# A change to a kernel

A Trainium2 kernel in raw Bass. Each change is traced through the code before it is run; then its result is given, and at the end why.

## The inputs

From the reference program:

~~~python
kernel_name = 'mk_flamingo_gated_d1_seqx_r4_7cdfb2'
~~~

The reference program's inputs, by name, type and shape:

~~~text
x: float32 [8, 512, 256]
ctx_512: float32 [8, 512, 128]
g_xattn: float32 [1]
g_ffn: float32 [1]
L0_xattn_Wq: float32 [256, 1024]
L0_xattn_Wk: float32 [128, 1024]
L0_xattn_Wv: float32 [128, 1024]
L0_xattn_Wo: float32 [1024, 256]
L0_xattn_bo: float32 [256]
L0_ffn_gate_w: float32 [8, 256]
L0_ffn_expert_w: float32 [8, 256, 256]
L0_ffn_expert_b: float32 [8, 256]
~~~

## The kernel

This version passes the check below. Parts that the changes do not touch are left out, as marked.

~~~python
import math
from contextlib import ExitStack
import concourse.bass as bass
from concourse import mybir
F32 = mybir.dt.float32
F32R = mybir.dt.float32r
F16 = mybir.dt.float16
ALU = mybir.AluOpType
ACT = mybir.ActivationFunctionType
AX = mybir.AxisListType
P = 128
BATCHES, TOKENS, DIM = 8, 512, 256
CTX, HEADS, HEAD = 128, 16, 64
INNER = HEADS * HEAD
EXPERTS = 8
TT = TOKENS // P
LC = DIM // P
PAIRS = HEADS // 2
HALVES = INNER // 512
EC = EXPERTS * DIM // 512
GROUP = 2
EPS = 1e-5
SCALE = HEAD ** -0.5
WIDE = 64 + EXPERTS
P_SHIFT = 7 * math.log(2.0)
V_RANGE = 30000.0
W_RANGE = 2.0 ** 14
X_SCALE = 2.0 ** 10
Q_SCALE = 2.0 ** -14
ROUNDS = PAIRS // GROUP
MT = TT // 2
HH = HEADS // HALVES
PRO, FIRST, LOOP, LAST, EPI = "pro", "first", "loop", "last", "epi"
PE_ORDER = {
# ... lines 35 to 67 left out
ACT_ORDER = {
# ... lines 69 to 90 left out
DVE_ORDER = {
# ... lines 92 to 133 left out
POOL_ORDER = {
# ... lines 135 to 150 left out
VALUES_BACK, LOW_BACK, EXP_BACK, COPY_BACK = 6, 1, 0, 0
MAXIMUM_BACK, NORMALISE_BACK = 0, 3
PF_SLOTS, P_SLOTS, PT_SLOTS = 3, 4, 8
UNITS = PAIRS * TT
LOOPED = 3
SLOTS = 3
LATE = 12
def job_of(token):
    kind = token.rstrip("0123456789,")
    return (kind,) + tuple(int(n) for n in token[len(kind):].split(",") if n)
def summing(name):
    return name[0] in ("bias", "pair", "expert")
NO_JOBS = ("scores", "values", "pj", "lsum")
PLACED = {kind: [job_of(token) for row in rows for token in row.split() if token not in NO_JOBS]
          for kind, rows in PE_ORDER.items()}
NEXT_JOBS = [("xt", 0), ("xt", 1), ("bound",), ("q", 0), ("k", 0), ("q", 1), ("k", 1)]
LATE_JOBS = [("ot", PAIRS - 2), ("ot", PAIRS - 1)] + [("wo", ROUNDS - 1, j) for j in range(MT)]
GATE_STEPS = 18
ROUTED = [0, 6, 12, GATE_STEPS]
POOL_PARTS = {kind: [part for row in rows for part in row.split()] for kind, rows in POOL_ORDER.items()}
HOLDS = {kind: {int(part[-1]): parts[:n].count("low") - LOW_BACK for n, part in enumerate(parts)
                if part.startswith("hold")} for kind, parts in POOL_PARTS.items()}
LAST_EXPERTS = [("expert", t, e) for t in range(TT) for e in range(EC)]
DELAYED = [('pair', 0, 0), ('pair', 1, 6), ('pair', 0, 1), ('pair', 0, 2), ('pair', 1, 3)]
LAST_JOBS = (DELAYED[:3] + [("x2t", 0), ("x2t", 1)] + DELAYED[3:] + [("logits",)] + LAST_EXPERTS[:TT] + [("gates",)] + LAST_EXPERTS[TT:-3]
             + [("bias", 0), ("bias", 1)] + LAST_EXPERTS[-3:])
PRO_JOBS = 5
NEXT_X2T = [name for name in LAST_JOBS if name[0] == "x2t"][0]
ON_PE = UNITS - 2
BUSY_PRO = {("xt", 0): 15, ("bound",): 10, ("q", 0): 3}
BUSY_EPI = {NEXT_X2T: 2}
JOBS = {PRO: NEXT_JOBS, EPI: LATE_JOBS + LAST_JOBS}
JOBS.update(PLACED)
SPLIT = ("q", "k", "v", "xt", "ot", "x2t")
DEFERRED = NEXT_JOBS[PRO_JOBS:]
HI = {kind: [n for n in names if n[0] in SPLIT] for kind, names in JOBS.items()}
BANKS = 3
EXTRA_BANKS = 4
class Iteration:
    def __init__(self, kind, b, turn):
        self.kind, self.b, self.turn = kind, b, turn
    def slot(self, p):
        return (PAIRS * self.turn + p) % SLOTS
    def ring(self, p, t, n):
        return (PAIRS * TT * self.turn + p * TT + t) % n
    def pair_slot(self, name):
        return self.slot(name[1] + (PAIRS if self.kind != PRO and name in NEXT_JOBS else 0))
    def batch(self, name):
        return self.b + (1 if self.kind != PRO and name in NEXT_JOBS else 0)
    def keys_done(self, lists, p):
        if p >= 2:
            return self.last_done(lists, ("q", p), ("k", p))
        before = lists[PRO if self.kind == FIRST else FIRST if self.b == 1 else LOOP]
        return self.start(lists) - (len(before) - 1 - max(before.index(("q", p)), before.index(("k", p))))
    def start(self, lists):
        n = {kind: len(names) for kind, names in lists.items()}
        return {PRO: 0, FIRST: n[PRO], LOOP: (self.b - 1) * n[LOOP] + (n[PRO] + n[FIRST]),
                LAST: n[PRO] + n[FIRST] + (BATCHES - 2) * n[LOOP],
                EPI: n[PRO] + n[FIRST] + (BATCHES - 2) * n[LOOP] + n[LAST]}[self.kind]
    def done(self, lists, name):
        return self.start(lists) + (lists[self.kind].index(name) + 1)
    def last_done(self, lists, *names):
        return self.start(lists) + (max(lists[self.kind].index(name) for name in names) + 1)
    def bank(self, name):
        start, after = self.start(JOBS), self.after_loop(name)
        if after is None:
            return (start + JOBS[self.kind].index(name)) % BANKS
        return (after + BANKS) % (BANKS + EXTRA_BANKS)
    def after_loop(self, name):
        if self.kind != EPI:
            return None
        n = JOBS[EPI].index(name) - JOBS[EPI].index(DELAYED[0])
        return n if n >= 0 else None
    def summed_before(self, name):
        summed = [m for m in JOBS[self.kind] if summing(m) and m not in DELAYED]
        n = summed.index(name)
        return summed[n - 1] if n else None
    def pair_before(self, name):
        summed = [m for m in JOBS[self.kind] if m[0] in ("bias", "pair") and m[1] == name[1]]
        n = summed.index(name)
        return summed[n - 1] if n else None
    def pairs_done(self, name):
        pairs = [m for m in JOBS[self.kind] if m[0] == "pair"]
        return (self.b - 1) * len([m for m in JOBS[LOOP] if m[0] == "pair"]) + (pairs.index(name) + 1)
    def free_wait(self, name):
        n, after = self.done(JOBS, name), self.after_loop(name)
        if after is None:
            return n
        reused = n - EXTRA_BANKS
        return reused if after < EXTRA_BANKS else max(reused, n - after + BANKS - 1)
def build(nc, x, kv_t, g_xattn, g_ffn, wq, wk, wv, wo, bo, gate_t, expert_t, expert_b, out):
# ... lines 242 to 245 left out
    with ctx:
        def sb(name, shape, dt=F32):
            return ctx.enter_context(nc.sbuf_tensor(name, shape, dt))
        def bank(name):
            return ctx.enter_context(nc.psum_tensor(name, [P, 512], F32))
        def banks(name):
            return ctx.enter_context(nc.psum_tensor(name, [P, 2, 512], F32))
        def sem(name):
            return ctx.enter_context(nc.semaphore(name))
# ... lines 255 to 289 left out
        x2 = sb("x2", [P, TT, DIM])
        xn = sb("xn", [P, TT, DIM])
# ... lines 292 to 295 left out
        QH = sb("QH", [P, SLOTS, TOKENS], F16)
        QL = sb("QL", [P, SLOTS, TOKENS], F16)
        KH = sb("KH", [P, SLOTS, TOKENS], F16)
        KL = sb("KL", [P, SLOTS, TOKENS], F16)
# ... lines 300 to 302 left out
        o_n = sb("o_n", [P, 2, TT, P])
# ... lines 304 to 332 left out
        comb = m2
# ... lines 334 to 342 left out
        ST = [banks("ST0"), banks("ST1")]
        MB = [bank(f"MB{n}") for n in range(BANKS)]
        PV = bank("PV")
        sums_q, sums_c, sums_late, sums_w = PV[:, 496:498], PV[:, 498:500], PV[:, 500:507], PV[:, 508:510]
        SHARED = MB + [ST[n][:, i, :] for n in range(2) for i in range(2)]
# ... lines 348 to 370 left out
        job_ready, job_hi, job_free = sem("job_ready"), sem("job_hi"), sem("job_free")
        max_done, shift_ready = sem("max_done"), sem("shift_ready")
        st_ready, st_free = sem("st_ready"), sem("st_free")
        tail_turned, tail_hi, tail_lo = sem("tail_turned"), sem("tail_hi"), sem("tail_lo")
        p_hi, p_lo = sem("p_hi"), sem("p_lo")
        hi_turned = [sem(f"hi_turned{t}") for t in range(TT)]
        lo_turned = [sem(f"lo_turned{t}") for t in range(TT)]
        pv_ready, den_ready, o_ready = sem("pv_ready"), sem("den_ready"), sem("o_ready")
        lg_sum, lg_max, lg_exp, comb_ready = sem("lg_sum"), sem("lg_max"), sem("lg_exp"), sem("comb_ready")
        gate_step, sum_step, pair_half = sem("gate_step"), sem("sum_step"), sem("pair_half")
        y_out = sem("y_out")
        block = ctx.enter_context(nc.Block())
        def unit_count(b, p, t):
            return b * (PAIRS * TT) + (p * TT + t + 1)
        def pair_count(b, p):
            return b * PAIRS + (p + 1)
        def head_count(b, h):
            return b * HEADS + (h + 1)
        def turned_by_pe(it, m, part):
            return pt_s[:, it.ring(*divmod(m, TT), PT_SLOTS), part, :, :, :].rearrange("p h k q -> p h (k q)")
        def values_bank(it, m):
            if it.kind == LAST and m // 2 == ON_PE // 2 - 1:
                return SHARED[Iteration(EPI, BATCHES, BATCHES % LOOPED).bank(LATE_JOBS[2])]
            return PV
        def pair_rows(i):
            return slice(HEAD * i, HEAD * i + HEAD)
# ... lines 397 to 401 left out
        CONST_POOL = EXPERTS + 11
        CONST_DVE = 2
        def run(row, before=None, after=None):
            def turn(it):
                if before:
                    before(it)
                for n in range(UNITS):
                    row(it, n)
                if after:
                    after(it)
            turn(Iteration(FIRST, 0, 0))
            for b in range(1, BATCHES - 1):
                turn(Iteration(LOOP, b, b % LOOPED))
            turn(Iteration(LAST, BATCHES - 1, (BATCHES - 1) % LOOPED))
        @block.sync
        def _(sp):
            sp.dma_start(xin[:, 0:2, :], x_v[:, 0:2, :]).then_inc(x_half, 16)
            sp.dma_start(xin[:, 2:TT, :], x_v[:, 2:TT, :]).then_inc(x_in, 16)
            sp.dma_start(kvin[:, :], kv_v[:, 0, :]).then_inc(kv_in, 16)
            sp.dma_start(stage_q[:, :, early], wq_v[:, :, early]).then_inc(wq_in, 16)
            sp.dma_start(stage_q[:, :, rest], wq_v[:, :, rest]).then_inc(wq_rest_in, 16)
            sp.dma_start(stage_k[:, :], wk).then_inc(wk_in, 16)
            sp.dma_start(stage_v[:, :], wv).then_inc(wv_in, 16)
            sp.dma_start(gates[:, 0:1], g_xattn.partition_broadcast(P)).then_inc(small_in, 16)
            sp.dma_start(gates[:, 1:2], g_ffn.partition_broadcast(P)).then_inc(small_in, 16)
            sp.dma_start(bo_t[:, :], bo.partition_broadcast(P)).then_inc(small_in, 16)
            sp.wait_ge(const_pool, 1)
            for row0 in (0, 32, 64):
                sp.dma_start(eb[row0:row0 + EXPERTS, :], expert_b).then_inc(small_in, 16)
            sp.dma_start(gt_f[:, :, :], gate_t.rearrange("(c p) e -> p c e", p=P)).then_inc(small_in, 16)
            def turn_hi(it, p, t):
                n = unit_count(it.b, p, t)
                sp.wait_ge(p_hi, n)
                sp.wait_ge(pv_ready, n)
                sp.dma_start_transpose(pt_s[:, it.ring(p, t, PT_SLOTS), 0, :, :, :].rearrange("p h k q -> p (h k) q"),
                                       p_s[:, it.ring(p, t, P_SLOTS), 0, :, :].rearrange("p h k -> p (h k)"))\
                  .then_inc(hi_turned[t], 16)
            def turn_lo(it, p, t):
                sp.wait_ge(p_lo, unit_count(it.b, p, t) + PF_SLOTS)
                sp.dma_start_transpose(pt_s[:, it.ring(p, t, PT_SLOTS), 1, :, :, :].rearrange("p h k q -> p (h k) q"),
                                       p_s[:, it.ring(p, t, P_SLOTS), 1, :, :].rearrange("p h k -> p (h k)"))\
                  .then_inc(lo_turned[t], 16)
            def before(it):
                if it.kind != LAST:
                    sp.wait_ge(kmax_step, it.b + 1)
                    sp.wait_ge(kv_hi, it.b + 1)
                    sp.wait_ge(kv_lo, it.b + 1)
                    sp.dma_start(kvin[:, :], kv_v[:, bass.ds(it.b + 1, 1), :].rearrange("c a k -> c (a k)"))\
                      .then_inc(kv_in, 16)
            def row(it, n):
                if it.kind == FIRST and n == 0:
                    sp.dma_start(stage_o[:, :, :], wo.rearrange("(c p) n -> p c n", p=P)).then_inc(wo_in, 16)
                    sp.dma_start(stage_e[:, :, :], expert_t.rearrange("(c p) n -> p c n", p=P)).then_inc(ex_in, 16)
                if it.kind != LAST or n < ON_PE:
                    turn_hi(it, *divmod(n, TT))
                    turn_lo(it, *divmod(n, TT))
                if n == 9 and it.kind != LAST:
                    sp.wait_ge(ln1_done, it.b + 1)
                    sp.wait_ge(x_bias, it.b + 1)
                    sp.dma_start(xin[:, :, :], x_v[:, bass.ds(it.b * TT + TT, TT), :]).then_inc(x_in, 16)
            def after(it):
                if it.kind == LOOP:
                    store(it, [name for name in JOBS[LOOP] if summing(name)][-1], it.b - 1)
            def store(it, name, m):
                sp.wait_ge(job_free, it.done(JOBS, name) + BANKS)
                sp.dma_start(out_v[:, bass.ds(m * TT, TT), :], acc[:, :, :]).then_inc(y_out, 16)
            run(row, before=before, after=after)
            epi = Iteration(EPI, BATCHES, BATCHES % LOOPED)
            store(epi, DELAYED[-1], BATCHES - 2)
            for t in range(TT):
                sp.wait_ge(job_free, epi.last_done(JOBS, ("bias", t // 2), ("expert", t, EC - 1)) + BANKS)
                sp.dma_start(out_v[:, (BATCHES - 1) * TT + t:(BATCHES - 1) * TT + t + 1, :],
                             x2[:, t:t + 1, :]).then_inc(y_out, 16)
            sp.wait_ge(y_out, 16 * BATCHES + 16 * TT)
        @block.gpsimd
        def _(pool):
# ... lines 478 to 492 left out
            def power(n, var, rstd_done, shift_done):
                pool.wait_ge(var, n)
                pool.tensor_scalar(ve[:, :], mv[:, :, 1], EPS, X_SCALE ** -2, ALU.add, ALU.mult).then_inc(rstd_done, 1)
                pool.wait_ge(rstd_done, 3 * n - 2)
                pool.tensor_tensor(rstd[:, :], ve[:, :], minus_half[:, :], ALU.pow).then_inc(rstd_done, 1)
                pool.wait_ge(rstd_done, 3 * n - 1)
                pool.tensor_tensor(shift[:, :], mv[:, :, 0], rstd[:, :], ALU.mult).then_inc(rstd_done, 1)
                pool.wait_ge(rstd_done, 3 * n)
                pool.tensor_tensor(shift[:, :], zero[:, :], shift[:, :], ALU.subtract).then_inc(shift_done, 1)
            def normed(src, n, shift_done, done):
                pool.wait_ge(shift_done, n)
                for t in range(TT):
                    last = pool.tensor_scalar(xn[:, t, :], src[:, t, :], rstd[:, t:t + 1], shift[:, t:t + 1],
                                              ALU.mult, ALU.add)
                last.then_inc(done, 1)
            def first_norm(it):
                pool.wait_ge(job_free, it.start(JOBS) + BANKS if it.kind == FIRST else
                             it.done(JOBS, ("logits",)) + BANKS)
                normed(xin, it.b + 2, ln1_shift, ln1_done)
            def second_norm(it):
                pool.wait_ge(job_free, it.start(JOBS) + BANKS)
                normed(acc, it.b, ln2_shift, ln2_done)
            def low(it, p, u):
                pool.wait_ge(p_hi, unit_count(it.b, p, u))
                before, slot = divmod(p * TT + u - P_SLOTS, TT), it.ring(p, u, P_SLOTS)
                if it.kind != FIRST or before[0] >= 0:
                    pool.wait_ge(lo_turned[before[1]], 16 * pair_count(it.b, before[0]))
                pool.tensor_tensor(p_s[:, slot, 1, :, :], pf[:, it.ring(p, u, PF_SLOTS), :, :], p_s[:, slot, 0, :, :],
                                   ALU.subtract).then_inc(p_lo, 1)
            def scales(of):
                pool.wait_ge(scale_done, of + 1)
                pool.tensor_tensor(root[:, :], s_val[:, :], half[:, :], ALU.pow).then_inc(scale_root, 1)
                pool.wait_ge(scale_root, of + 1)
                pool.tensor_tensor(k_mul[:, of % 2:of % 2 + 1], v_mul[:, of % 2, 1:2], root[:, :], ALU.mult)\
                    .then_inc(scale_ready, 1)
                pool.tensor_scalar(q_out[:, of % 2:of % 2 + 1], root[:, :], Q_SCALE, 1.0, ALU.mult, ALU.mult)\
                    .then_inc(scale_ready, 1)
            def context_low(of):
                pool.wait_ge(kv_hi, of + 1)
                pool.wait_ge(kv_scale, of + 1)
                pool.tensor_scalar(kvin[:, :], kvin[:, :], c_mul[:, 0:1], 1.0, ALU.mult, ALU.mult).then_inc(kv_scaled, 1)
                pool.wait_ge(kv_scaled, of + 1)
                pool.tensor_tensor(kv_s[:, 1, :], kvin[:, :], kv_s[:, 0, :], ALU.subtract).then_inc(kv_lo, 1)
            def weight_low(n, w, raw, cols, of):
                pool.wait_ge(w_hi, 3 + n)
                pool.tensor_scalar(raw[:, cols], raw[:, cols], w_mul[:, of:of + 1], 1.0, ALU.mult, ALU.mult)\
                    .then_inc(w_scaled, 1)
                pool.wait_ge(w_scaled, n + 1)
                pool.tensor_tensor(w[:, 1, cols], raw[:, cols], w[:, 0, cols], ALU.subtract).then_inc(w_lo, 1)
            def residual(it):
                pool.wait_ge(x_in, 16 * it.b + 16)
                if it.kind == FIRST:
                    pool.wait_ge(const_dve, 1)
                else:
                    pool.wait_ge(job_free, it.last_done(JOBS, *LATE_JOBS[2:]) + BANKS)
                pool.tensor_tensor(x2[:, :, :], xin[:, :, :],
                                   bo_t[:, :].unsqueeze(1).broadcast_to([P, TT, DIM]), ALU.add)\
                    .then_inc(x_bias, 1)
# ... lines 551 to 556 left out
            def before(it):
                count.update(low=-LOW_BACK)
            def row(it, n):
                for part in POOL_ORDER[it.kind][n].split():
# ... lines 561 to 567 left out
                    elif part == "hold3" and it.kind != FIRST:
                        pool.wait_ge(comb_ready, it.b)
                    elif part == "residual":
                        residual(it)
# ... lines 572 to 576 left out
                        second_norm(it)
                    elif part == "norm1" and it.kind != LAST:
                        first_norm(it)
                    elif part == "context" and it.kind != LAST:
                        context_low(it.b + 1)
                    elif part == "scale" and it.kind != LAST:
                        scales(it.b + 1)
            run(row, before=before)
            power(BATCHES, ln2_var, ln2_rstd, ln2_shift)
        @block.scalar
        def _(act):
            def take_hi(it, name):
                act.wait_ge(job_ready, it.done(JOBS, name))
                m = SHARED[it.bank(name)]
                kind = name[0]
                of = it.batch(name)
                if kind == "q":
                    act.wait_ge(scale_ready, 2 * of + 2)
                    last = act.activation(QH[:, it.pair_slot(name), :], m[:, :], ACT.Copy,
                                          scale=q_out[:, of % 2:of % 2 + 1])
                elif kind == "k":
                    act.wait_ge(scale_ready, 2 * of + 2)
                    last = act.activation(KH[:, it.pair_slot(name), :], m[:, :], ACT.Copy,
                                          scale=k_mul[:, of % 2:of % 2 + 1])
                elif kind == "xt":
                    last = act.activation(xt_s[:, 0, name[1], :], m[:, :], ACT.Copy)
                elif kind == "x2t":
                    last = act.activation((xt_s if it.kind == EPI else x2t_s)[:, 0, name[1], :], m[:, :], ACT.Copy)
                elif kind == "ot":
                    last = act.activation(ot_s[:, 0, name[1] % GROUP, :], m[:, :], ACT.Copy)
                else:
                    t, g = name[1:3]
                    act.wait_ge(scale_done, it.b + 1)
                    last = act.activation(v_s[:, 0, t, g * HH:(g + 1) * HH, 0:HEAD],
                                          m[:, :].rearrange("p (h d) -> p h d", d=HEAD), ACT.Copy,
                                          scale=v_mul[:, of % 2, 0:1])
                last.then_inc(job_hi, 1)
            pro = Iteration(PRO, 0, 0)
            for name in [job for job in JOBS[PRO][:PRO_JOBS] if job in HI[PRO]]:
                take_hi(pro, name)
                if name == ("xt", LC - 1):
# ... lines 618 to 621 left out
                    act.wait_ge(kv_scale, 1)
                    act.activation(kv_s[:, 0, :], kvin[:, :], ACT.Copy, scale=c_mul[:, 0:1]).then_inc(kv_hi, 1)
                    act.wait_ge(w_scale, 1)
                    act.activation(wk_s[:, 0, early], stage_k[:, early], ACT.Copy, scale=w_mul[:, 1:2])\
                       .then_inc(w_hi, 1)
                    act.activation(wk_s[:, 0, rest], stage_k[:, rest], ACT.Copy, scale=w_mul[:, 1:2])\
                       .then_inc(w_hi, 1)
                    act.activation(wv_s[:, 0, :], stage_v[:, :], ACT.Copy, scale=w_mul[:, 0:1]).then_inc(w_hi, 1)
                if name == ("k", 0):
                    act.activation(wq_s[:, 0, :, rest], stage_q[:, :, rest], ACT.Copy, scale=q_mul[:, 0:1])\
# ... lines 632 to 634 left out
            def context_high(it):
                act.wait_ge(kv_in, 16 * it.b + 32)
                act.wait_ge(job_ready, it.last_done(JOBS, ("k", PAIRS - 1), ("v", TT - 1, 1)))
                act.wait_ge(kv_scale, it.b + 2)
                act.activation(kv_s[:, 0, :], kvin[:, :], ACT.Copy, scale=c_mul[:, 0:1]).then_inc(kv_hi, 1)
            count = {}
            def before(it):
                count.update(hi=0, exp=-EXP_BACK, copy=-COPY_BACK)
            def row(it, n):
                b, kind = it.b, it.kind
                for part in ACT_ORDER[kind][n].split():
# ... lines 646 to 655 left out
                    elif part == "lg":
                        act.wait_ge(late_scale, 1)
                        act.activation(gt_s[:, :, 0, :], gt_f[:, :, :], ACT.Copy, scale=late_mul[:, 2:3])\
                           .then_inc(gate_hi, 1)
                        act.activation(eb_s[:, :], eb[:, :], ACT.Copy, scale=eb_mul[0:WIDE, 0:1]).then_inc(gate_hi, 1)
                    elif part == "lh":
                        act.wait_ge(late_scale, 1)
                        raw, hi, _, of = late[at]
                        act.activation(hi, raw, ACT.Copy, scale=late_mul[:, of:of + 1]).then_inc(late_hi, 1)
                    elif part == "copy":
                        if (at >= 0 or kind != FIRST) and (kind != LAST or at < ON_PE):
# ... lines 667 to 671 left out
            def exponential(b, p, u):
                n = unit_count(b, p, u)
                act.wait_ge(shift_ready, n)
                act.wait_ge(p_lo, n)
                for i in range(2):
                    last = act.activation(pf[:, (n - 1) % PF_SLOTS, i, :], ST[u % 2][:, i, :], ACT.Exp,
                                          bias=shifts[:, u % 2, i:i + 1])
                last.then_inc(st_free, 1)
            def probabilities(it, p, u):
                act.wait_ge(st_free, unit_count(it.b, p, u) + 2)
                before = divmod(p * TT + u - P_SLOTS, TT)
                if it.kind != FIRST or before[0] >= 0:
                    act.wait_ge(hi_turned[before[1]], 16 * pair_count(it.b, before[0]))
                act.activation(p_s[:, it.ring(p, u, P_SLOTS), 0, :, :], pf[:, it.ring(p, u, PF_SLOTS), :, :], ACT.Copy).then_inc(p_hi, 1)
            def logit_exp(it):
                act.wait_ge(job_free, it.done(JOBS, ("logits",)) + BANKS)
                act.wait_ge(late_scale, 1)
                act.activation(prob[:, :, :], logit[:, :, :], ACT.Exp, scale=g_back[:, 0:1]).then_inc(lg_exp, 1)
            run(row, before=before)
            for m in range(UNITS - max(EXP_BACK, COPY_BACK), UNITS):
                if m >= UNITS - EXP_BACK:
                    exponential(BATCHES - 1, *divmod(m, TT))
                if UNITS - COPY_BACK <= m < ON_PE:
                    probabilities(Iteration(LAST, BATCHES - 1, (BATCHES - 1) % LOOPED), *divmod(m, TT))
            last_batch = Iteration(LAST, BATCHES - 1, (BATCHES - 1) % LOOPED)
            for m in range(ON_PE, UNITS):
                act.wait_ge(tail_turned, m - ON_PE + 1)
                act.wait_ge(pv_ready, unit_count(BATCHES - 1, *divmod(m, TT)))
                act.activation(turned_by_pe(last_batch, m, 0), ST[m % 2][:, :, :], ACT.Copy).then_inc(tail_hi, 1)
            for name in HI[EPI]:
                take_hi(Iteration(EPI, BATCHES, BATCHES % LOOPED), name)
            logit_exp(Iteration(EPI, BATCHES, BATCHES % LOOPED))
        @block.vector
        def _(dve):
            dve.memset(ones[:, :], 1.0).then_inc(job_free, BANKS)
            dve.memset(r1[:, :], 0.0).then_inc(st_free, 2)
            dve.memset(r2[:, :], 0.0).then_inc(p_lo, PF_SLOTS)
            dve.memset(rden[:, :], 0.0).then_inc(pv_ready, PT_SLOTS)
            dve.memset(rstd[:, :], 0.0).then_inc(o_ready, 1)
            dve.memset(p2[:, :, :], 0.0).then_inc(y_out, 16)
            def sums(src, n, tiles=range(TT)):
                for t in tiles:
                    last = dve.bn_stats(stats[:, t, :], src[:, t, :])
                if t == TT - 1:
                    last.then_inc(n, 1)
            def moments(n, count, var):
                dve.wait_ge(n, count)
                dve.memset(pause[:, :], 0.0)
                for t in range(TT):
                    last = dve.bn_aggr(mv[:, t, :], stats[:, t, :])
                last.then_inc(var, 1)
            def apply(src, rstd_done, count):
                dve.wait_ge(rstd_done, 3 * count - 1)
                for t in range(TT):
                    dve.tensor_scalar(xn[:, t, :], src[:, t, :], mv[:, t, 0:1], rstd[:, t:t + 1],
                                      ALU.subtract, ALU.mult).then_inc(tile_normed, 1)
            def bound(b):
                dve.wait_ge(kv_in, 16 * b + 16)
                dve.tensor_reduce(kmax[:, :], kvin[:, :], AX.X, ALU.max, apply_absolute_value=True)\
                   .then_inc(kmax_step, 1)
            def after_summed(it, name):
                before = it.summed_before(name)
                if before is None:
                    dve.wait_ge(comb_ready, it.b)
                else:
                    dve.wait_ge(job_free, it.done(JOBS, before) + BANKS)
            def take(it, name):
                m = SHARED[it.bank(name)]
                kind = name[0]
                if kind not in SPLIT:
                    dve.wait_ge(job_ready, it.done(JOBS, name))
                if kind == "wo":
                    _, r, j = name
                    if r == 0:
                        dve.wait_ge(x_bias, it.b + 1)
                    of = it.b
                    if r == ROUNDS - 1:
                        of = it.b - 1
                        if it.kind != EPI:
                            dve.wait_ge(y_out, 16 * it.b)
                    dst = acc if r == ROUNDS - 1 and it.kind != EPI else x2
# ... lines 753 to 762 left out
                elif kind == "logits":
                    parts_ = m[:, 0:2 * TT * EXPERTS].rearrange("p (t a e) -> p t e a", t=TT, a=2)
                    raw = m[:, 2 * TT * EXPERTS:3 * TT * EXPERTS].rearrange("p (t e) -> p t e", t=TT)
                    dve.tensor_reduce(raw, parts_, AX.X, ALU.add).then_inc(lg_sum, 1)
                    dve.wait_ge(lg_sum, it.b)
                    dve.tensor_reduce(less[:, :], raw, AX.X, ALU.max, negate=True).then_inc(lg_max, 1)
                    dve.wait_ge(lg_max, it.b)
                    last = dve.tensor_tensor(logit[:, :, :], raw, over(less), ALU.add)
                elif kind == "bias":
                    j = name[1]
                    if it.kind == EPI:
                        after_summed(it, name)
                    elif it.pair_before(name) is None:
                        dve.wait_ge(comb_ready, it.b)
                    else:
                        dve.wait_ge(job_free, it.done(JOBS, it.pair_before(name)) + BANKS)
                    y = x2 if it.kind == EPI else acc
                    last = dve.tensor_tensor(y[:, 2 * j:2 * j + 2, :], m[:, :].rearrange("p (a n) -> p a n", a=2),
                                             y[:, 2 * j:2 * j + 2, :], ALU.add)
                elif kind == "expert":
                    _, t, e = name
                    after_summed(it, name)
                    for i in range(2):
                        last = dve.scalar_tensor_tensor(x2[:, t, :], m[:, DIM * i:DIM * (i + 1)],
                                                        comb[:, t, 2 * e + i:2 * e + i + 1], x2[:, t, :],
                                                        ALU.mult, ALU.add)
                        if i == 0:
                            last.then_inc(sum_step, 1)
                            dve.wait_ge(sum_step, t * EC + e + 1)
                elif kind == "pair":
                    _, j, e = name
                    before = it.pair_before(name) if it.kind != EPI else JOBS[EPI][JOBS[EPI].index(name) - 1]
                    if before is None:
                        dve.wait_ge(comb_ready, it.b)
                    elif before[0] == "pair" and it.kind != EPI:
                        dve.wait_ge(pair_half, it.pairs_done(before))
                    else:
                        dve.wait_ge(job_free, it.done(JOBS, before) + BANKS)
                    for i in range(2):
                        if i == 1 and before is not None and it.kind != EPI:
                            dve.wait_ge(job_free, it.done(JOBS, before) + BANKS)
                        t = 2 * j + i
                        last = dve.scalar_tensor_tensor(acc[:, t, :], m[:, DIM * i:DIM * (i + 1)],
                                                        comb[:, t, e:e + 1], acc[:, t, :], ALU.mult, ALU.add)
                        if i == 0 and it.kind != EPI:
                            last.then_inc(pair_half, 1)
                if kind not in SPLIT:
                    last.then_inc(job_free, 1)
                    if kind == "bound":
                        of = 0 if it.kind == PRO else it.b + 1
                        dve.wait_ge(job_free, it.done(JOBS, name) + BANKS)
                        if of:
                            dve.reciprocal(c_mul[:, :], c_div[:, :]).then_inc(kv_scale, 1)
                        dve.reciprocal(v_rec[:, :], v_div[:, :]).then_inc(v_step, 1)
                        dve.wait_ge(v_step, of + 1)
                        for n in range(2):
                            dve.tensor_scalar(v_mul[:, of % 2, n:n + 1], v_rec[:, n:n + 1], w_div[:, n:n + 1],
                                              c_div[:, 0:1], ALU.mult, ALU.mult)
                        if of:
                            output_scale(of)
                        dve.tensor_scalar(s_val[:, :], v_div[:, 1:2], q_back[:, 0:1], None, ALU.mult).then_inc(scale_done, 1)
                        dve.wait_ge(scale_done, of + 1)
                    return
                dve.wait_ge(job_hi, it.done(HI, name))
                if kind in ("q", "k"):
                    h_s, l_s = (QH, QL) if kind == "q" else (KH, KL)
# ... lines 829 to 840 left out
                else:
                    t, g = name[1:3]
                    last = dve.scalar_tensor_tensor(v_s[:, 1, t, g * HH:(g + 1) * HH, 0:HEAD],
# ... lines 844 to 846 left out
                                                    ALU.mult, ALU.subtract)
                last.then_inc(job_free, 1)
            def maximum(b, p, t):
                dve.wait_ge(st_ready, unit_count(b, p, t))
                dve.tensor_reduce(nmax[:, t % 2, :, 0], ST[t % 2][:, :, :], AX.X, ALU.max, negate=True)\
                   .then_inc(max_done, 1)
            def shift_of(b, p, t):
                dve.wait_ge(max_done, unit_count(b, p, t))
                dve.tensor_reduce(shifts[:, t % 2, :], nmax[:, t % 2, :, :], AX.X, ALU.add).then_inc(shift_ready, 1)
            def normalise(it, p, half):
                b = it.b
                n = head_count(b, 2 * p + half)
                if half == 0 and p < 0:
                    dve.wait_ge(job_ready, it.start(JOBS))
                elif half == 0 and (p >= 2 or it.kind != FIRST):
                    dve.wait_ge(job_ready, it.done(JOBS, ("ot", (p - 2) % PAIRS)))
                outs = values_bank(it, p * TT + 2 * half)[:, 0:4 * (HEAD + 1)].rearrange("p (n d) -> p n d", n=4)
                dve.wait_ge(pv_ready, unit_count(b, p, 2 * half + 1) + PT_SLOTS)
# ... lines 865 to 881 left out
            def output_scale(b):
                dve.tensor_scalar(o_mul[:, b % 2:b % 2 + 1], v_div[:, 0:1], o_back[:, 0:1], None, ALU.mult)
            def query_maximum():
                for n, (cols, landed) in enumerate(((early, wq_in), (rest, wq_rest_in))):
                    dve.wait_ge(landed, 16)
                    last = dve.tensor_reduce(wq_max[:, n:n + 1], stage_q[:, :, cols], AX.XY, ALU.max,
                                             apply_absolute_value=True)
                last.then_inc(wq_largest, 1)
            def query_scale():
                dve.wait_ge(wq_summed, 1)
                dve.tensor_reduce(q_back[:, :], sums_q, AX.X, ALU.max).then_inc(wq_scale, 1)
                dve.wait_ge(wq_scale, 1)
                dve.tensor_scalar(q_div[:, :], q_back[:, :], 1.0 / W_RANGE, 1e-30, ALU.mult, ALU.max)\
                   .then_inc(wq_scale, 1)
                dve.wait_ge(wq_scale, 2)
                dve.tensor_scalar(q_back[:, :], q_div[:, :], SCALE / (X_SCALE * Q_SCALE), None, ALU.mult)
                dve.reciprocal(q_mul[:, :], q_div[:, :]).then_inc(wq_scale, 1)
            def weight_maxima():
                for n, (raw, landed) in ((1, (stage_k[:, :], wk_in)), (0, (stage_v[:, :], wv_in))):
                    dve.wait_ge(landed, 16)
                    last = dve.tensor_reduce(kv_w_max[:, n:n + 1], raw, AX.X, ALU.max, apply_absolute_value=True)
                last.then_inc(kv_largest, 1)
            def context_scale():
                dve.wait_ge(kv_summed, 1)
                dve.tensor_scalar(c_div[:, :], sums_c[:, 0:1], 1.0 / W_RANGE, 1e-30, ALU.mult, ALU.max).then_inc(c_step, 1)
                dve.wait_ge(c_step, 1)
                dve.reciprocal(c_mul[:, :], c_div[:, :]).then_inc(kv_scale, 1)
            def weight_scales():
                dve.wait_ge(kv_w_summed, 1)
                dve.tensor_scalar(w_div[:, :], sums_w, 1.0 / W_RANGE, 1e-30, ALU.mult, ALU.max).then_inc(w_step, 1)
                dve.wait_ge(w_step, 1)
                dve.reciprocal(w_mul[:, :], w_div[:, :]).then_inc(w_scale, 1)
            def early_keys():
                dve.wait_ge(w_hi, 2)
                dve.scalar_tensor_tensor(wk_s[:, 1, early], stage_k[:, early], w_mul[:, 1:2], wk_s[:, 0, early],
                                         ALU.mult, ALU.subtract).then_inc(wk_lo, 1)
            def early_queries():
                dve.wait_ge(w_hi, 1)
                dve.wait_ge(wq_scale, 3)
                dve.scalar_tensor_tensor(wq_s[:, 1, :, early], stage_q[:, :, early], q_mul[:, 0:1],
                                         wq_s[:, 0, :, early], ALU.mult, ALU.subtract).then_inc(wq_lo, 1)
# ... lines 923 to 935 left out
            def rest_of_queries():
                dve.wait_ge(w_hi, 5)
                dve.scalar_tensor_tensor(wq_s[:, 1, :, rest], stage_q[:, :, rest], q_mul[:, 0:1],
                                         wq_s[:, 0, :, rest], ALU.mult, ALU.subtract).then_inc(wq_rest_lo, 1)
# ... lines 940 to 953 left out
            def late_scales():
# ... lines 955 to 965 left out
                dve.scalar_tensor_tensor(e_back[:, :], late_div[:, 1:2], 1.0 / X_SCALE, tg[:, 1:2], ALU.mult, ALU.mult)
                dve.tensor_scalar(g_back[:, :], late_div[:, 2:3], 1.0 / X_SCALE, None, ALU.mult).then_inc(late_step, 1)
                dve.wait_ge(late_step, 4)
                output_scale(0)
                dve.tensor_scalar(eb_mul[:, :], late_mul[:, 1:2], X_SCALE, None, ALU.mult).then_inc(late_scale, 1)
            def gate_parts():
                dve.wait_ge(late_scale, 1)
                dve.wait_ge(gate_hi, 2)
                dve.scalar_tensor_tensor(gt_s[:, :, 1, :], gt_f[:, :, :], late_mul[:, 2:3], gt_s[:, :, 0, :],
                                         ALU.mult, ALU.subtract).then_inc(gate_lo, 1)
                dve.scalar_tensor_tensor(eb_s[32:32 + EXPERTS, :], eb[32:32 + EXPERTS, :], eb_mul[32:32 + EXPERTS, :],
                                         eb_s[32:32 + EXPERTS, :].bitcast(F32), ALU.mult, ALU.subtract)\
                   .then_inc(const_dve, 1)
            def constants():
                dve.wait_ge(tanh_done, 1)
                dve.tensor_scalar(bo_t[:, :], bo_t[:, :], tg[:, 0:1], None, ALU.mult).then_inc(const_dve, 1)
            first_jobs()
            count = {}
            def before(it):
                count.update(take=0, shift=0, maximum=-MAXIMUM_BACK, normalise=-NORMALISE_BACK)
            def row(it, n):
                b, kind = it.b, it.kind
                for part in DVE_ORDER[kind][n].split():
# ... lines 989 to 1028 left out
                    elif part == "sums2" and kind != FIRST:
                        dve.wait_ge(job_free, it.last_done(JOBS, *LATE_JOBS[2:]) + BANKS)
                        dve.wait_ge(ln1_done, b + 1)
                        sums(acc, ln2_step)
# ... lines 1033 to 1036 left out
            ROUTE_PARTS = 4
            def over(v):
                return v[:, :].unsqueeze(2).broadcast_to([P, TT, EXPERTS])
            def route(it, part):
                m = it.b - 1
                n = [ROUTED[part - 1]]
                def then(ins):
                    n[0] += 1
                    ins.then_inc(gate_step, 1)
                    dve.wait_ge(gate_step, m * GATE_STEPS + n[0])
                def candidates(src):
                    then(dve.tensor_reduce(r1[:, :], src[:, :, :], AX.X, ALU.max))
                    then(dve.tensor_tensor(w1[:, :, :], src[:, :, :], over(r1), ALU.is_equal))
                    then(dve.tensor_tensor(w1[:, :, :], w1[:, :, :],
                                           order[:, :].unsqueeze(1).broadcast_to([P, TT, EXPERTS]), ALU.mult))
                def first(mask):
                    then(dve.tensor_reduce(r1[:, :], w1[:, :, :], AX.X, ALU.max))
                    then(dve.tensor_tensor(mask[:, :, :], w1[:, :, :], over(r1), ALU.is_equal))
# ... lines 1055 to 1066 left out
                else:
# ... lines 1068 to 1075 left out
                    dve.tensor_tensor(comb_w[:, :, 64:WIDE].bitcast(F32R), comb[:, :, :], comb_w[:, :, 0:EXPERTS],
                                      ALU.subtract).then_inc(comb_ready, 1)
            run(row, before=before)
            epi = Iteration(EPI, BATCHES, BATCHES % LOOPED)
# ... lines 1080 to 1082 left out
            def low_of_last(m):
                dve.wait_ge(tail_hi, m - ON_PE + 1)
                dve.tensor_tensor(turned_by_pe(last_batch, m, 1), ST[m % 2][:, :, :], turned_by_pe(last_batch, m, 0),
                                  ALU.subtract).then_inc(tail_lo, 1)
            for m in range(UNITS // 2 - NORMALISE_BACK, UNITS // 2):
                if m == max(UNITS // 2 - 3, UNITS // 2 - NORMALISE_BACK):
                    low_of_last(ON_PE)
                normalise(last_batch, m // 2, m % 2)
                if m == UNITS // 2 - 3:
                    low_of_last(ON_PE + 1)
                if m == UNITS // 2 - 2:
                    take(epi, LATE_JOBS[0])
            for name in JOBS[EPI][1:]:
                if name != DELAYED[0]:
                    take(epi, name)
                if name == ("wo", ROUNDS - 1, 0):
                    dve.wait_ge(job_free, epi.done(JOBS, name) + BANKS)
                    dve.wait_ge(ln1_done, BATCHES)
                    sums(x2, ln2_step, range(0, 2))
                if name == ("wo", ROUNDS - 1, MT - 1):
                    dve.wait_ge(job_free, epi.done(JOBS, name) + BANKS)
                    sums(x2, ln2_step, range(2, TT))
                    moments(ln2_step, BATCHES, ln2_var)
# ... lines 1106 to 1111 left out
        def _(pe):
            def parts(dst, terms):
                n = 3 * len(terms)
                k = 0
                for (s_hi, s_lo), (m_hi, m_lo) in terms:
                    for s, m in ((s_hi, m_hi), (s_hi, m_lo), (s_lo, m_hi)):
                        last = pe.matmul(dst, s, m, start=(k == 0), stop=(k == n - 1))
                        k += 1
                return last
            def tile(t):
                return slice(t * P, (t + 1) * P)
            def turned(bank_, src, normed=None):
                for t in range(TT):
                    if normed is not None:
                        pe.wait_ge(tile_normed, normed + t + 1)
                    last = pe.transpose(bank_[:, tile(t)], src(t), ident[:, :])
                return last
            def produce(it, name):
# ... lines 1130 to 1139 left out
                elif kind == "wo":
                    pe.wait_ge(job_free, it.last_done(JOBS, ("ot", name[1] * GROUP), ("ot", name[1] * GROUP + 1)) + BANKS)
                    if it.kind == FIRST:
                        pe.wait_ge(late_lo, PAIRS // 2)
# ... lines 1144 to 1160 left out
                elif kind == "logits":
                    pe.wait_ge(job_hi, it.last_done(HI, ("x2t", 0), ("x2t", 1)))
                    pe.wait_ge(job_free, it.last_done(JOBS, ("x2t", 0), ("x2t", 1)) + BANKS)
                elif kind == "gates":
                    pe.wait_ge(comb_ready, it.b)
                elif kind == "bias":
                    pe.wait_ge(const_dve, CONST_DVE)
                    pe.wait_ge(job_free, it.done(JOBS, ("gates",)) + BANKS)
                elif kind == "q" and it.kind != PRO and name in NEXT_JOBS:
                    pe.wait_ge(job_free, it.last_done(JOBS, ("xt", 0), ("xt", 1)) + BANKS)
                pe.wait_ge(job_free, it.free_wait(name))
                if kind == "xt":
                    c = name[1]
# ... lines 1174 to 1220 left out
                else:
                    _, r, j = name
                    for i in range(2):
                        q = tile(2 * j + i)
                        last = parts(m[:, DIM * i:DIM * (i + 1)],
                                     [((ot_s[:, 0, k, q], ot_s[:, 1, k, q]),
                                       (wo_s[:, 0, r * GROUP + k, :], wo_s[:, 1, r * GROUP + k, :]))
                                      for k in range(GROUP)])
                last.then_inc(job_ready, 1)
            def outputs_last(it, k):
                pe.wait_ge(job_free, it.done(JOBS, LATE_JOBS[k]) + BANKS)
                pe.wait_ge(o_ready, head_count(BATCHES - 1, HEADS - 2) + 1)
                for name in LATE_JOBS[2:]:
# ... lines 1234 to 1244 left out
            def scores(it, p, t):
                b, s = it.b, it.slot(p)
                pe.wait_ge(st_free, unit_count(b, p, t))
                terms = ((QH, KH), (QL, KH), (QH, KL))
                for n, (queries, keys) in enumerate(terms):
                    for i in range(2):
                        r = pair_rows(i)
                        last = pe.matmul(ST[t % 2][:, i, :], queries[r, s, tile(t)], keys[r, s, :], start=(n == 0),
                                         stop=(n == len(terms) - 1))
                last.then_inc(st_ready, 1)
# ... lines 1255 to 1275 left out
            def summed(dst, largest, done):
                pe.matmul(dst, ones[:, 0:1].broadcast_to([P, P]), largest, start=True, stop=True).then_inc(done, 1)
            def keep_busy(n):
                for _ in range(n):
                    pe.matmul(ST[1][:, 1, 0:P], ident[:, :], ident[:, :], start=True, stop=True)
# ... lines 1281 to 1302 left out
            def before(it):
                count.update(values=-VALUES_BACK)
# ... lines 1305 to 1336 left out
            def turn_last(m):
                pe.wait_ge(st_free, unit_count(BATCHES - 1, *divmod(m, TT)) + 2)
                for i in range(2):
                    for k in range(TT):
                        last = pe.transpose(ST[m % 2][:, i, tile(k)], pf[:, last_batch.ring(*divmod(m, TT), PF_SLOTS), i, tile(k)], ident[:, :])
                last.then_inc(tail_turned, 1)
# ... lines 1343 to 1358 left out
def kernel(x, ctx_512, g_xattn, g_ffn, L0_xattn_Wq, L0_xattn_Wk, L0_xattn_Wv, L0_xattn_Wo, L0_xattn_bo,
# ... lines 1360 to 1375 left out
    aps = {n: nc.dram_tensor(n, a.shape, mybir.dt.from_np(a.dtype), kind="ExternalInput").ap()
           for n, a in ins.items()}
    out = nc.dram_tensor("out", (BATCHES, TOKENS, DIM), F32, kind="ExternalOutput").ap()
# ... lines 1379 to 1382 left out
~~~

## The check

Each version is built for the chip and then run in the instruction-level simulator with its race detector on. The run must end, and the outputs must be finite and agree with the reference within bounds. A version can fail by a data race, a semaphore race, a deadlock, NaN or inf, wrong values, a read of memory that it has not written, or a refusal by the build. The simulator fills memory that was never written with NaN and refuses most reads of bytes that still belong to an earlier tile.

## Change 1, to the kernel above

~~~diff
--- before.py
+++ after.py
@@ -171,6 +171,7 @@
 HOLDS = {kind: {int(part[-1]): parts[:n].count("low") - LOW_BACK for n, part in enumerate(parts)
                 if part.startswith("hold")} for kind, parts in POOL_PARTS.items()}
 LAST_EXPERTS = [("expert", t, e) for t in range(TT) for e in range(EC)]
+HELPED = [("expert", t, 0) for t in range(1, TT)]
 DELAYED = [('pair', 0, 0), ('pair', 1, 6), ('pair', 0, 1), ('pair', 0, 2), ('pair', 1, 3)]
 LAST_JOBS = (DELAYED[:3] + [("x2t", 0), ("x2t", 1)] + DELAYED[3:] + [("logits",)] + LAST_EXPERTS[:TT] + [("gates",)] + LAST_EXPERTS[TT:-3]
              + [("bias", 0), ("bias", 1)] + LAST_EXPERTS[-3:])
@@ -222,7 +223,7 @@
         n = JOBS[EPI].index(name) - JOBS[EPI].index(DELAYED[0])
         return n if n >= 0 else None
     def summed_before(self, name):
-        summed = [m for m in JOBS[self.kind] if summing(m) and m not in DELAYED]
+        summed = [m for m in JOBS[self.kind] if summing(m) and m not in DELAYED + HELPED]
         n = summed.index(name)
         return summed[n - 1] if n else None
     def pair_before(self, name):
@@ -378,8 +379,13 @@
         pv_ready, den_ready, o_ready = sem("pv_ready"), sem("den_ready"), sem("o_ready")
         lg_sum, lg_max, lg_exp, comb_ready = sem("lg_sum"), sem("lg_max"), sem("lg_exp"), sem("comb_ready")
         gate_step, sum_step, pair_half = sem("gate_step"), sem("sum_step"), sem("pair_half")
+        gated, gated_half, gated_sum = sem("gated"), sem("gated_half"), sem("gated_sum")
         y_out = sem("y_out")
         block = ctx.enter_context(nc.Block())
+        def shares(t):
+            if t == TT - 1:
+                return o_n[:, 0, :, :].rearrange("p t d -> p (t d)")
+            return xn[:, 2 * (t - 1):2 * t, :].rearrange("p t n -> p (t n)")
         def unit_count(b, p, t):
             return b * (PAIRS * TT) + (p * TT + t + 1)
         def pair_count(b, p):
@@ -583,6 +589,12 @@
                         scales(it.b + 1)
             run(row, before=before)
             power(BATCHES, ln2_var, ln2_rstd, ln2_shift)
+            for n, (_, t, _) in enumerate(HELPED):
+                pool.wait_ge(gated, 2 * n + 1)
+                pool.tensor_tensor(x2[:, t, :], x2[:, t, :], shares(t)[:, 0:DIM], ALU.add).then_inc(gated_half, 1)
+                pool.wait_ge(gated_half, n + 1)
+                pool.wait_ge(gated, 2 * n + 2)
+                pool.tensor_tensor(x2[:, t, :], x2[:, t, :], shares(t)[:, DIM:2 * DIM], ALU.add).then_inc(gated_sum, 1)
         @block.scalar
         def _(act):
             def take_hi(it, name):
@@ -700,7 +712,16 @@
                 act.activation(turned_by_pe(last_batch, m, 0), ST[m % 2][:, :, :], ACT.Copy).then_inc(tail_hi, 1)
             for name in HI[EPI]:
                 take_hi(Iteration(EPI, BATCHES, BATCHES % LOOPED), name)
-            logit_exp(Iteration(EPI, BATCHES, BATCHES % LOOPED))
+            epi = Iteration(EPI, BATCHES, BATCHES % LOOPED)
+            logit_exp(epi)
+            act.wait_ge(comb_ready, BATCHES)
+            for name in HELPED:
+                _, t, e = name
+                act.wait_ge(job_ready, epi.done(JOBS, name))
+                m = SHARED[epi.bank(name)]
+                for i in range(2):
+                    act.activation(shares(t)[:, DIM * i:DIM * (i + 1)], m[:, DIM * i:DIM * (i + 1)], ACT.Copy,
+                                   scale=comb[:, t, 2 * e + i:2 * e + i + 1]).then_inc(gated, 1)
         @block.vector
         def _(dve):
             dve.memset(ones[:, :], 1.0).then_inc(job_free, BANKS)
@@ -729,6 +750,9 @@
                 dve.wait_ge(kv_in, 16 * b + 16)
                 dve.tensor_reduce(kmax[:, :], kvin[:, :], AX.X, ALU.max, apply_absolute_value=True)\
                    .then_inc(kmax_step, 1)
+            def after_helped(it, name):
+                n = JOBS[it.kind].index(name)
+                return JOBS[EPI][n - 1] if it.kind == EPI and n else None
             def after_summed(it, name):
                 before = it.summed_before(name)
                 if before is None:
@@ -740,6 +764,8 @@
                 kind = name[0]
                 if kind not in SPLIT:
                     dve.wait_ge(job_ready, it.done(JOBS, name))
+                if after_helped(it, name) in HELPED:
+                    dve.wait_ge(gated, 2 * HELPED.index(after_helped(it, name)) + 2)
                 if kind == "wo":
                     _, r, j = name
                     if r == 0:
@@ -782,13 +808,15 @@
                 elif kind == "expert":
                     _, t, e = name
                     after_summed(it, name)
+                    if ("expert", t, e - 1) in HELPED:
+                        dve.wait_ge(gated_sum, HELPED.index(("expert", t, e - 1)) + 1)
                     for i in range(2):
                         last = dve.scalar_tensor_tensor(x2[:, t, :], m[:, DIM * i:DIM * (i + 1)],
                                                         comb[:, t, 2 * e + i:2 * e + i + 1], x2[:, t, :],
                                                         ALU.mult, ALU.add)
                         if i == 0:
                             last.then_inc(sum_step, 1)
-                            dve.wait_ge(sum_step, t * EC + e + 1)
+                            dve.wait_ge(sum_step, [m for m in LAST_EXPERTS if m not in HELPED].index(name) + 1)
                 elif kind == "pair":
                     _, j, e = name
                     before = it.pair_before(name) if it.kind != EPI else JOBS[EPI][JOBS[EPI].index(name) - 1]
@@ -807,7 +835,7 @@
                         if i == 0 and it.kind != EPI:
                             last.then_inc(pair_half, 1)
                 if kind not in SPLIT:
-                    last.then_inc(job_free, 1)
+                    last.then_inc(job_free, 2 if after_helped(it, name) in HELPED else 1)
                     if kind == "bound":
                         of = 0 if it.kind == PRO else it.b + 1
                         dve.wait_ge(job_free, it.done(JOBS, name) + BANKS)
@@ -1093,7 +1121,7 @@
                 if m == UNITS // 2 - 2:
                     take(epi, LATE_JOBS[0])
             for name in JOBS[EPI][1:]:
-                if name != DELAYED[0]:
+                if name != DELAYED[0] and name not in HELPED:
                     take(epi, name)
                 if name == ("wo", ROUNDS - 1, 0):
                     dve.wait_ge(job_free, epi.done(JOBS, name) + BANKS)
~~~

### Trace

1. The diff, hunk by hunk.
- `HELPED` names ("expert",1,0), ("expert",2,0) and ("expert",3,0).
- `summed_before` drops `HELPED` from its chain.
- Three new semaphores appear: `gated`, `gated_half`, `gated_sum`. `shares(t)` places 512 floats in `xn[:, 0:2]` (t=1), `xn[:, 2:4]` (t=2) or `o_n[:, 0]` (t=3).
- Pool, after its last `power`, adds both halves of a share into `x2[:, t, :]`.
- ACT, after `logit_exp`, waits for `comb_ready`, then writes scaled halves from the job's PSUM bank into `shares(t)`.
- DVE: `after_helped` is new; `take` gains a `gated` wait, an expert `gated_sum` wait, a renumbered `sum_step` and a `job_free` increment of 2. Its epilogue loop skips helped jobs.

2. Job order in `JOBS[EPI]`. EC = 8*256/512 = 4, so there are 16 expert jobs. Indices: 0-1 ot, 2-3 wo, 4-6 pairs, 7-8 x2t, 9-10 pairs, 11 logits, 12-15 experts (0,0)-(0,3), 16 gates, 17-20 experts (1,0)-(1,3), 21-24 experts (2,0)-(2,3), 25 expert (3,0), 26 bias 0, 27 bias 1, 28-30 experts (3,1)-(3,3). The helped indices are 17, 21 and 25; their successors are (1,1), (2,1) and bias 0.

3. Does the `job_free` count still match? Only DVE increments it here. Job 18 adds 2 for jobs 17 and 18, job 22 adds 2, and job 26 adds 2. Its value after job 18 is `done((1,1)) + BANKS`, as before. Every successor waits `gated` at 2, 4 or 6 first, so the credit for a helped bank comes only after ACT has read that bank. The count is sound.

4. Can the late credit deadlock PE? For jobs far enough past the switch, `reused = n - EXTRA_BANKS` means job k needs job k-7 freed (initial credit 3). A helped k-7 is credited when k-6 is taken, and PE issues k-6 before k. Job 24 needs 17, credited by 18. ACT needs only `job_ready` and `comb_ready` for its part. No cycle appears in the printed waits.

5. `gated` and `sum_step`. ACT alone increments `gated`, in program order, reaching 1..6. ScalarE's queue is strict FIFO as the Trainium skill's PSUM page states, and every waiter uses a threshold on this single source. `sum_step` is now indexed in the list without helped jobs: (0,0) is 1, (1,1) is 5, (2,1) is 8, (3,1) is 11, (3,3) is 13. Thirteen increments in that same take order agree with it.

6. Is the scratch free when ACT writes it? `xn` was last read by the x2t transposes. ACT's `take_hi` waits `job_ready` for x2t, and the expert's `job_ready` lies later still. `o_n[:, 0]` feeds the ot transposes of job 0, also covered by a later `job_ready` value. `outputs_last` and `normalise` are partly left out, but job 25's `job_ready` follows all late jobs on PE. `comb` is complete at `act.wait_ge(comb_ready, BATCHES)`. Operands are legal: ACT reads PSUM and writes fp32 SBUF with a [P,1] scale, and Pool touches SBUF only.

7. Pool's own chain. The first add waits `gated` 2n+1; the second waits `gated_half` n+1 and `gated` 2n+2. The read-after-write on `x2[:, t, :]` is therefore fenced. Pool's first read of `x2` follows `comb_ready` 8 through ACT, hence after the wo takes whose `job_free` DVE waited for before `sums(x2, ...)`. That closes.

8. Which DVE instructions touch `x2` tiles that Pool adds to, and do they wait for Pool? Tile 1: expert (1,1) waits `gated_sum` 1 before its accumulate, so (1,2), (1,3) and bias 0 follow. Tile 2: expert (2,1) waits `gated_sum` 2, so bias 1's use of tile 2 follows. Tile 3: the only wait is
`if ("expert", t, e - 1) in HELPED: dve.wait_ge(gated_sum, ...)`
for expert (3,1), value 3. That is job 28.

9. What lies on tile 3 before job 28? Bias 1 is job 27. It runs
`last = dve.tensor_tensor(y[:, 2 * j:2 * j + 2, :], ..., y[:, 2 * j:2 * j + 2, :], ALU.add)`
with `y = x2` and j = 1, so it reads and writes `x2[:, 2:4, :]`, tile 3 included. Its waits are: `job_ready` for itself; `after_helped` gives bias 0, not in `HELPED`, so no `gated` wait; and `after_summed`, which is `job_free` for bias 0. None is a Pool semaphore.

10. Does bias 0's wait help? Bias 0 waits `gated` 6, so both ACT halves for t=3 are done. But `gated` 6 is exactly what releases Pool's second add,
`pool.tensor_tensor(x2[:, t, :], x2[:, t, :], shares(t)[:, DIM:2 * DIM], ALU.add)`.
It proves nothing about Pool's completion, not even of the first add. Pool in turn waits only on `gated` and `gated_half`, never on bias 1. The highest Pool count DVE has observed is `gated_sum` 2. Both engines therefore read-modify-write `x2[:, 3, :]` with no edge in either direction.

11. Could PE order the two indirectly? PE's printed waits for bias are `const_dve`, gates and `free_wait`, all on DVE or `job_free`; no PE line shown waits on `gated_sum`. In the original, expert (3,0) was a DVE job before bias 0, and the `job_free` chain ordered it ahead of bias 1. Excluding it from `summed_before` removed that edge, and the replacement sits one job too late.

12. Remaining places. The final store waits `job_free` of expert (t,3) and the bias; for t=1..3 those follow the `gated_sum` waits, so stored tiles include Pool's adds. The helped PSUM banks are read by ACT alone, and their neighbours are other banks by the 7-way rotation, so no bank conflict appears.

13. Weighing. Counts, banks, scratch and deadlock close. What remains is the unordered pair on `x2[:, 3, :]`: Pool's adds for helped job (3,0) against DVE's bias 1. It is missing on every schedule. A lost update could also give wrong values, but only on some timings, while the race detector should meet the missing edge first. The forecast is a data race.

Verdict before the run: it fails with a data race (chance of passing: 4 in 100).

### Result

The version failed with a data race.

~~~text
RaceCondition: Single-core race (core 0)
READ(x2) without proper synchronization with prior op WRITE(x2) which is Pool instruction #456, but this READ is only synchronized with Pool instructions through #454.
Prior Instruction I-2552 :  PL TensorTensor wait:S[gated]>=6 out=[dt.float32@x2_set+768:[[1024, 128], [1, 256]]] in=[dt.float32@x2_set+768:[[1024, 128], [1, 256]], dt.float32@o_n_set+256:[[1024, 128], [1, 256]]] op=AluOpType.add  update:S[gated_sum]++1
Current Instruction I-8993 : DVE TensorTensor wait:S[job_free]>=519 out=[dt.float32@x2_set+512:[[1024, 128], [1, 512]]] in=[dt.float32@ST1_set:[[1024, 128], [1, 512]], dt.float32@x2_set+512:[[1024, 128], [1, 512]]] op=AluOpType.add  update:S[job_free]++1
~~~

## Trying a fix

Steps 9 and 10 found it: Pool #456 (I-2552, `gated`>=6) is the second add on `x2[:, 3, :]`, offset 768. DVE I-8993 is bias 1 over offset 512 onward, with `job_free`>=519. Its Pool knowledge ends at #454, the last add for tile 2, `gated_sum` 2.

~~~diff
--- before.py
+++ after.py
@@ -799,4 +799,5 @@
                     if it.kind == EPI:
                         after_summed(it, name)
+                        dve.wait_ge(gated_sum, HELPED.index(("expert", 2 * j + 1, 0)) + 1)
                     elif it.pair_before(name) is None:
                         dve.wait_ge(comb_ready, it.b)
~~~

Bias 0 now waits for `gated_sum` 1, which expert (1,1) already had, and bias 1 for 3, so both Pool adds on tiles 2 and 3 precede it. Pool needs only `gated` 6, which bias 0 has already awaited, so no cycle arises. No increment or job count changes. The remaining risk is a second fault in the last three experts or the stores, whose printed waits appear complete. Chance of passing: 90 in 100.

The patched version passed the check.

The pass confirms that the missing order was the one before bias 1 and that no further fault shows in the simulator; the patched version was not run on a chip. The patch cures the fault. Only its value for `j` = 1 was lacking: for bias 0 it repeats what expert (1,1) awaited. All of bias 1 now waits for Pool's adds on tile 3, although only its use of tile 3 needs that order; its use of tile 2 was already ordered by `gated_sum` 2. A wait of 3 under `j == 1` would do as well.

## Why change 1 failed

The rule comes from the Trainium skill's architecture page: engines run independently, and unsynchronised access to the same memory is a real hazard. A signal that starts Pool's add does not show its end. In the passing kernel DVE itself took expert (3,0), and `job_free` ordered it before the biases. Both engines read, add and write back tile 3, so a chip could lose an update, depending on timing (not run).

The trace in hindsight. Steps 8 to 10 decided it, and they hold. Bias 1 recounts to bank (23 + 3) % 7 = 5, which is `ST1`'s first half, as the message shows.

Step 6 rested partly on left-out lines: the last uses of `xn` and `o_n` are not among the lines printed. The patched version keeps that scratch and passes, so the simulator finds no conflict there. It also keeps the job order and the increments of 2, so its pass supports the credit and deadlock reasoning of steps 3 and 4. No second fault showed.

To carry over. When part of an accumulation moves to another engine, list every later instruction touching that tile, including wider ones such as a bias over two tiles, and check that each is ordered, directly or through other waits, after the helper's completion or wholly before the helper's access. The signal that starts the helper does not show its completion.
